# A change to a kernel

A Trainium2 kernel in raw Bass. Each change is traced through the code before it is run; then its result is given, and at the end why.

## The inputs

The reference program's inputs, by name, type and shape:

~~~text
L0_attn_x: float32 [1, 1024, 256]
L0_attn_wq: float32 [2048, 256]
L0_attn_wk: float32 [512, 256]
L0_attn_wv: float32 [512, 256]
L0_attn_wo: float32 [256, 2048]
L0_attn_q_gamma: float32 [128]
L0_attn_k_gamma: float32 [128]
L0_ffn_sw1: float32 [2, 256, 176]
L0_ffn_sb1: float32 [2, 176]
L0_ffn_sw2: float32 [2, 176, 256]
L0_ffn_sb2: float32 [2, 256]
L0_ffn_rw1: float32 [32, 256, 176]
L0_ffn_rb1: float32 [32, 176]
L0_ffn_rw2: float32 [32, 176, 256]
L0_ffn_rb2: float32 [32, 256]
L0_ffn_router_w: float32 [256, 32]
L0_ffn_router_b: float32 [32]
~~~

## The kernel

This version passes the check below. Parts that the changes do not touch are left out, as marked.

~~~python
from contextlib import ExitStack
import concourse.bass as bass
from concourse import mybir
F32 = mybir.dt.float32
F32R = mybir.dt.float32r
U32 = mybir.dt.uint32
ALU = mybir.AluOpType
ACT = mybir.ActivationFunctionType
AX = mybir.AxisListType
P = 128
T, D = 1024, 256
H, KVH, HD = 16, 4, 128
G = H // KVH
NT = T // P
DC = D // P
QB = 512
NB = T // QB
CAP, RMS_EPS, LN_EPS = 50.0, 1e-6, 1e-5
SCALE = HD ** -0.5
NE, NS, HID, TOPK = 32, 2, 176, 6
EROWS = P // NE
NROUTED = HID // EROWS
NSHARED = -(-NS * HID // P)
HEAD_STEPS = (
# ... lines 25 to 30 left out
STEP_WIDTH = (1024, 1024, 512, 1024, 1024)
STEP_MASKS = (((0, 1, 128), (512, 2, 128)), (), ((0, 2, 256),), (), ((0, 1, 128), (512, 2, 128)))
STEP_ADDS = (
# ... lines 34 to 39 left out
NSTEP = len(HEAD_STEPS)
STEPS = G * NSTEP
PAIRS = NB * G
HI_ON_ACT = (1, 3)
HALF = NT // NB
LOOP_START = 10
def last_step(p):
    return NSTEP * (p // NB) + (2, 4)[p % NB]
def pairs(n, lag, end):
    return [p for p in range(NB * end // NSTEP) if last_step(p) + lag == n]
def q_heads(n, lead, end):
    return [j for j in range(2, end // NSTEP) if NSTEP * j - lead == n]
def q_halves(n, leads, end):
    return [(j, b) for b in range(NB) for j in q_heads(n, leads[b], end)]
OUT_UNITS = [(b, d) for b in range(NB) for d in range(DC)]
OUT_STEP = 25
LOOP, LAST = 2 * STEPS, STEPS
def slots(uses):
    return {u: (i % 2, uses[i - 2] if i >= 2 else None) for i, u in enumerate(uses)}
def step_uses(n, end):
    uses = []
    if OUT_STEP <= n < OUT_STEP + len(OUT_UNITS):
        uses.append(("out", n - OUT_STEP))
    if n + 2 < end:
        uses.append(("scores", n + 2))
    uses += [("q", j) for j in q_heads(n, 10, end)]
    return uses
FIRST_USES = [u for k in range(KVH) for u in (("q", k - KVH), ("v", k))] + [("q", 0), ("q", 1), ("scores", 0), ("scores", 1)]
PLAN_FIRST = slots(FIRST_USES + [u for n in range(LOOP_START) for u in step_uses(n, LOOP)])
CARRIED = [("scores", LOOP_START), ("scores", LOOP_START + 1)]
PLAN_LOOP = slots(CARRIED + [u for n in range(LOOP_START, LOOP_START + STEPS) for u in step_uses(n, LOOP)])
PLAN_LAST = slots(CARRIED + [u for n in range(LOOP_START, LOOP_START + STEPS) for u in step_uses(n, LAST)])
for u in CARRIED:
    assert PLAN_FIRST[u][0] == PLAN_LOOP[u][0] == PLAN_LOOP[u[0], u[1] + STEPS][0]
class Signal:
    def __init__(self, sem, per_round=1, credit=0, unit=1):
        self.sem, self.per_round, self.credit, self.unit = sem, per_round, credit, unit
    def value(self, g, n):
        return g * (self.per_round * self.unit) + (n + 1 + self.credit) * self.unit
def f32(ap):
    return ap.bitcast(F32)
def split3(stat_hi, stat_lo, move_hi, move_lo):
    return ((stat_hi, move_hi), (stat_lo, move_hi), (stat_hi, move_lo))
ADDS = [(h, i, a) for h in range(LOOP // NSTEP) for i in range(NSTEP) for a in STEP_ADDS[i]]
def last_add(n):
    return max(k for k, (h, i, _) in enumerate(ADDS) if NSTEP * h + i == n)
def attention(nc, kept, dram):
    resT, ident, minus_half = kept["resT"], kept["ident"], kept["minus_half"]
    with ExitStack() as ctx:
        def sb(name, shape, dt=F32):
            return ctx.enter_context(nc.sbuf_tensor(name, shape, dt))
        def signal(name, per_round=1, credit=0, unit=1):
            return Signal(ctx.enter_context(nc.semaphore(name)), per_round, credit, unit)
# ... lines 93 to 95 left out
        wo_raw = sb("wo_raw", [P, G, D])
        wo_hi, wo_lo = sb("wo_hi", [P, G, D], F32R), sb("wo_lo", [P, G, D], F32R)
        gammas = sb("gammas", [P, 2])
        ones = sb("ones", [P, 1])
        causal = sb("causal", [P, 2, P])
        q_square = sb("q_square", [P, T])
        q_raw = sb("q_raw", [P, T])
        q_var = sb("q_var", [P, NB, HALF])
        q_rinv = sb("q_rinv", [P, NB, HALF])
        q_norm = sb("q_norm", [P, NB, QB])
        qT_hi, qT_lo = sb("qT_hi", [P, 2, T], F32R), sb("qT_lo", [P, 2, T], F32R)
# ... lines 107 to 111 left out
        prob = sb("prob", [P, 2, 1024])
        prob_hi, prob_lo = sb("prob_hi", [P, 2, 1024], F32R), sb("prob_lo", [P, 2, 1024], F32R)
        prob_sum = sb("prob_sum", [P, 2, NB, QB])
        inv_sum = sb("inv_sum", [P, NB, HALF])
        o_raw = sb("o_raw", [P, NB, QB])
        o_norm = sb("o_norm", [P, NB, QB])
        oT_hi, oT_lo = sb("oT_hi", [P, G, T], F32R), sb("oT_lo", [P, G, T], F32R)
# ... lines 119 to 121 left out
        psum = ctx.enter_context(nc.psum_tensor("psum_attn", [P, 8, 512], F32))
        slot = [psum[:, 2 * s:2 * s + 2, :].rearrange("p b c -> p (b c)") for s in range(2)]
        o_ps = [psum[:, 4 + b, :] for b in range(NB)]
        x_ps = [psum[:, 6 + b, :] for b in range(NB)]
        def norm_ps(j, b):
            return (o_ps if j in (1, -1, -3) else x_ps)[b]
        def square_of(j):
            return prob[:, 0, :] if j in (1, -1, -3) else q_square[:]
        def raw_of(j):
            return prob[:, 1, :] if j in (1, -1, -3) else q_raw[:]
# ... lines 132 to 136 left out
        consts = signal("consts")
# ... lines 138 to 143 left out
        q_projected = signal("q_projected", G, credit=KVH)
        q_squared = signal("q_squared", G, credit=KVH)
        q_copied = signal("q_copied", G, credit=KVH)
        q_summed = signal("q_summed", NB * G, credit=NB * KVH)
        q_var_done = signal("q_var_done", NB * G, credit=NB * KVH)
        q_rinv_done = signal("q_rinv_done", NB * G, credit=NB * KVH)
        q_spread = signal("q_spread", NB * G, credit=NB * KVH)
        q_normed = signal("q_normed", NB * G, credit=NB * KVH)
        q_hi_done = signal("q_hi_done", NB * G)
        q_split = signal("q_split", NB * G)
# ... lines 154 to 161 left out
        prob_split = signal("prob_split", STEPS)
        added = signal("added", len(ADDS) // 2)
        weighted = signal("weighted", STEPS)
        sums_done = signal("sums_done", PAIRS)
        inv_done = signal("inv_done", PAIRS)
        spread = signal("spread", PAIRS)
        o_copied = signal("o_copied", PAIRS)
        o_normed = signal("o_normed", PAIRS)
        o_hi_done = signal("o_hi_done", PAIRS)
        o_split = signal("o_split", PAIRS)
        out_projected = signal("out_projected", len(OUT_UNITS))
        res_added = signal("res_added", len(OUT_UNITS))
        def hi_event(n):
            h, i = divmod(n, NSTEP)
            if i in HI_ON_ACT:
                return hi_act, h * len(HI_ON_ACT) + HI_ON_ACT.index(i)
            rest = [j for j in range(NSTEP) if j not in HI_ON_ACT]
            return hi_dve, h * len(rest) + rest.index(i)
        def mask_event(n):
            return 3 * (n // NSTEP) + (n % NSTEP) // 2
        def q_dst(j, b):
            return k_norm[:, j + KVH, b * QB:(b + 1) * QB] if j < 0 else q_norm[:, b, :]
        block = ctx.enter_context(nc.Block())
        @block.sync
        def _(sp):
            sp.dma_start(resT[:], dram["xT"]).then_inc(x_in.sem, 16)
            for n in range(2):
                sp.dma_start(wkv_raw[n], dram["wkv"][n]).then_inc(wkv_in[n].sem, 16)
            sp.dma_start(gammas[:], dram["gammas"]).then_inc(gammas_in.sem, 16)
            sp.dma_start(wq_raw[:], dram["wq"][0]).then_inc(wq_in.sem, 16)
            with sp.Fori(0, KVH - 1) as g:
                sp.wait_ge(wo_split.sem, wo_split.value(g, -1))
                sp.dma_start(wo_raw[:], dram["wo"][g]).then_inc(wo_in.sem, 16)
                sp.wait_ge(wq_split.sem, wq_split.value(g, 0))
                sp.dma_start(wq_raw[:], dram["wq"][g + 1]).then_inc(wq_in.sem, 16)
            sp.wait_ge(wo_split.sem, wo_split.value(KVH - 1, -1))
            sp.dma_start(wo_raw[:], dram["wo"][KVH - 1]).then_inc(wo_in.sem, 16)
        @block.gpsimd
        def _(pool):
            nc.gpsimd.memset(ones[:], 1.0).then_inc(consts.sem, 1)
            nc.gpsimd.memset(minus_half[:], -0.5).then_inc(consts.sem, 1)
            nc.gpsimd.memset(ident[:], 0.0).then_inc(consts.sem, 1)
            nc.gpsimd.memset(causal[:], 1.0).then_inc(consts.sem, 1)
            pool.wait_ge(consts.sem, consts.value(0, 3))
            nc.gpsimd.affine_select(out=ident[:], in_=ident[:], compare_op=ALU.not_equal, fill=1.0, base=0,
                                    pattern=[[-1, P]], channel_multiplier=1).then_inc(consts.sem, 1)
            nc.gpsimd.affine_select(out=causal[:], in_=causal[:], compare_op=ALU.is_ge, fill=0.0, base=0,
                                    pattern=[[0, 2], [1, P]], channel_multiplier=-1).then_inc(consts.sem, 1)
            pool.wait_ge(consts.sem, consts.value(0, 5))
            def inverse_rms(g, j, b):
                pool.wait_ge(q_var_done.sem, q_var_done.value(g, NB * j + b))
                nc.gpsimd.tensor_tensor(q_rinv[:, b, :], q_var[:, b, :], minus_half[:, 0:HALF],
                                        ALU.pow).then_inc(q_rinv_done.sem, 1)
            def step(g, n, end):
                if n < end and STEP_MASKS[n % NSTEP]:
                    pool.wait_ge(exp_done.sem, exp_done.value(g, n))
                    for first, blocks, stride in STEP_MASKS[n % NSTEP]:
                        part = prob[:, n % 2, first:first + blocks * stride].rearrange(
                            "p (b c) -> p b c", b=blocks)[:, :, 0:P]
                        last = nc.gpsimd.tensor_tensor(part, part, causal[:, 0:blocks, :], ALU.mult)
                    last.then_inc(masked.sem, 1)
                for j, b in q_halves(n, (7, 5), end):
                    inverse_rms(g, j, b)
            for j in range(-KVH, 2):
                for b in range(NB):
                    inverse_rms(0, j, b)
            for n in range(LOOP_START):
                step(0, n, LOOP)
            with pool.Fori(0, KVH - 1) as g:
                for n in range(LOOP_START, LOOP_START + STEPS):
                    step(g, n, LOOP)
            for n in range(LOOP_START, LOOP_START + STEPS):
                step(KVH - 1, n, LAST)
        @block.scalar
        def _(act):
# ... lines 237 to 241 left out
            def wq_hi_half(g, r):
                act.wait_ge(wq_in.sem, wq_in.value(g, r))
                if r > 0:
                    act.wait_ge(q_projected.sem, q_projected.value(g, G * r - 1))
                nc.scalar.activation(wq_hi[:], wq_raw[:], ACT.Copy).then_inc(wq_hi_done.sem, 1)
            def k_hi(g, r, b):
                cols = slice(b * QB, (b + 1) * QB)
                src = k_norm[:, r, cols] if isinstance(g, int) and g == 0 and r == 0 else k_norm[:, bass.ds(g + r, 1), cols]
                nc.scalar.activation(kT_hi[:, cols], src, ACT.Copy).then_inc(k_hi_done.sem, 1)
            def v_hi_half(g, r, b):
                tiles = slice(b * HALF, (b + 1) * HALF)
                src = v_all[:, r, tiles, :] if isinstance(g, int) and g == 0 and r == 0 else v_all[:, bass.ds(g + r, 1), tiles, :]
                nc.scalar.activation(v_hi[:, tiles, :], src, ACT.Copy).then_inc(v_hi_done.sem, 1)
            def leave_slot(g, j, plan):
                s, _ = plan["q", j]
                act.wait_ge(q_projected.sem, q_projected.value(g, j))
                before = j - 2 if j < 2 else j - 1
                if before >= -KVH:
                    act.wait_ge(q_summed.sem, q_summed.value(g, NB * before + NB - 1))
                nc.scalar.activation(square_of(j), slot[s], ACT.Square).then_inc(q_squared.sem, 1)
                if before >= -KVH:
                    act.wait_ge(q_normed.sem, q_normed.value(g, NB * before + NB - 1))
                gamma = gammas[:, 1:2] if j < 0 else gammas[:, 0:1]
                nc.scalar.activation(raw_of(j), slot[s], ACT.Copy, scale=gamma).then_inc(q_copied.sem, 1)
            def q_hi(g, j, b):
                act.wait_ge(q_normed.sem, q_normed.value(g, NB * j + b))
                nc.scalar.activation(qT_hi[:, j % 2, b * QB:(b + 1) * QB], q_norm[:, b, :],
                                     ACT.Copy).then_inc(q_hi_done.sem, 1)
            def step(g, n, end, plan):
                if n == LOOP_START and end == LOOP:
                    wq_hi_half(g, 1)
                for j in q_heads(n, 7, end):
                    leave_slot(g, j, plan)
                if n < end:
                    s, w = n % 2, STEP_WIDTH[n % NSTEP]
                    act.wait_ge(scored.sem, scored.value(g, n))
                    nc.scalar.activation(capped[:, s, 0:w], slot[plan["scores", n][0]][:, 0:w], ACT.Tanh,
                                         scale=SCALE / CAP).then_inc(tanh_done.sem, 1)
                    act.wait_ge(tanh_done.sem, tanh_done.value(g, n))
                    if n >= 2:
                        act.wait_ge(added.sem, added.value(g, last_add(n - 2)))
                    nc.scalar.activation(prob[:, s, 0:w], capped[:, s, 0:w], ACT.Exp,
                                         scale=CAP).then_inc(exp_done.sem, 1)
                    if n % NSTEP in HI_ON_ACT:
                        act.wait_ge(exp_done.sem, exp_done.value(g, n))
                        if n >= 2:
                            act.wait_ge(weighted.sem, weighted.value(g, n - 2))
                        nc.scalar.activation(prob_hi[:, s, 0:w], prob[:, s, 0:w], ACT.Copy).then_inc(hi_act.sem, 1)
                if n in (STEPS - 2, STEPS - 1) and end == LOOP:
                    k_hi(g, 1, n - (STEPS - 2))
                if n in (STEPS, STEPS + 1) and end == LOOP:
                    act.wait_ge(weighted.sem, weighted.value(g, n - 2))
                    v_hi_half(g, 1, n - STEPS)
                for p in pairs(n, 2, end):
                    act.wait_ge(weighted.sem, weighted.value(g, last_step(p)))
                    if p >= NB:
                        act.wait_ge(o_normed.sem, o_normed.value(g, p - NB))
                    nc.scalar.activation(o_raw[:, p % NB, :], o_ps[p % NB], ACT.Copy).then_inc(o_copied.sem, 1)
                for j, b in q_halves(n, (4, 2), end):
                    q_hi(g, j, b)
                for p in pairs(n, 6, end):
                    h, b = divmod(p, NB)
                    act.wait_ge(o_normed.sem, o_normed.value(g, p))
                    if p >= PAIRS:
                        act.wait_ge(out_projected.sem, out_projected.value(g, DC * b + DC - 1))
                    nc.scalar.activation(oT_hi[:, h % G, b * QB:(b + 1) * QB], o_norm[:, b, :],
                                         ACT.Copy).then_inc(o_hi_done.sem, 1)
                if n == LOOP_START + 2:
                    act.wait_ge(wo_in.sem, wo_in.value(g, 0))
                    nc.scalar.activation(wo_hi[:], wo_raw[:], ACT.Copy).then_inc(wo_hi_done.sem, 1)
# ... lines 312 to 339 left out
        def _(dve):
            dve.sem_inc(wo_split.sem, 1)
            def lo(out, whole, hi):
                return nc.vector.tensor_tensor(out, whole, f32(hi), ALU.subtract)
            dve.wait_ge(wkv_in[0].sem, wkv_in[0].value(0, 0))
            nc.vector.tensor_copy(wkv_hi[0], wkv_raw[0]).then_inc(wkv_hi_done[0].sem, 1)
            dve.wait_ge(wkv_hi_done[0].sem, wkv_hi_done[0].value(0, 0))
            lo(wkv_lo[0], wkv_raw[0], wkv_hi[0]).then_inc(wkv_split[0].sem, 1)
            dve.wait_ge(x_hi_done.sem, x_hi_done.value(0, 0))
            lo(xT_lo[:], resT[:], xT_hi[:]).then_inc(x_lo_done.sem, 1)
            dve.wait_ge(wkv_hi_done[1].sem, wkv_hi_done[1].value(0, 0))
            lo(wkv_lo[1], wkv_raw[1], wkv_hi[1]).then_inc(wkv_split[1].sem, 1)
            def wq_lo_half(g, r):
                dve.wait_ge(wq_hi_done.sem, wq_hi_done.value(g, r))
                lo(wq_lo[:], wq_raw[:], wq_hi[:]).then_inc(wq_split.sem, 1)
            def k_lo(g, r, b):
                cols = slice(b * QB, (b + 1) * QB)
                src = k_norm[:, r, cols] if isinstance(g, int) and g == 0 and r == 0 else k_norm[:, bass.ds(g + r, 1), cols]
                dve.wait_ge(k_hi_done.sem, k_hi_done.value(g, NB * r + b))
                lo(kT_lo[:, cols], src, kT_hi[:, cols]).then_inc(k_split.sem, 1)
            def v_lo_half(g, r, b):
                tiles = slice(b * HALF, (b + 1) * HALF)
                src = v_all[:, r, tiles, :] if isinstance(g, int) and g == 0 and r == 0 else v_all[:, bass.ds(g + r, 1), tiles, :]
                dve.wait_ge(v_hi_done.sem, v_hi_done.value(g, NB * r + b))
                lo(v_lo[:, tiles, :], src, v_hi[:, tiles, :]).then_inc(v_split.sem, 1)
            def mean_square(g, j, b):
                dve.wait_ge(q_summed.sem, q_summed.value(g, NB * j + b))
                if j > -KVH:
                    dve.wait_ge(q_rinv_done.sem, q_rinv_done.value(g, NB * (j - 1) + b))
                nc.vector.tensor_scalar(q_var[:, b, :], norm_ps(j, b)[:, 0:HALF], 1.0 / HD, RMS_EPS, ALU.mult,
                                        ALU.add).then_inc(q_var_done.sem, 1)
            def normalise_q(g, j, b):
                dve.wait_ge(q_spread.sem, q_spread.value(g, NB * j + b))
                dve.wait_ge(q_copied.sem, q_copied.value(g, j))
                nc.vector.tensor_tensor(q_dst(j, b), raw_of(j)[:, b * QB:(b + 1) * QB], norm_ps(j, b),
                                        ALU.mult).then_inc(q_normed.sem, 1)
            def q_lo(g, j, b):
                dve.wait_ge(q_hi_done.sem, q_hi_done.value(g, NB * j + b))
                cols = slice(b * QB, (b + 1) * QB)
                lo(qT_lo[:, j % 2, cols], q_norm[:, b, :], qT_hi[:, j % 2, cols]).then_inc(q_split.sem, 1)
            def step(g, n, end, plan):
                if n == LOOP_START and end == LOOP:
                    wq_lo_half(g, 1)
                for p in pairs(n, 5, end):
                    b = p % NB
                    dve.wait_ge(spread.sem, spread.value(g, p))
                    dve.wait_ge(o_copied.sem, o_copied.value(g, p))
                    if p >= NB:
                        dve.wait_ge(o_hi_done.sem, o_hi_done.value(g, p - NB))
                    nc.vector.tensor_tensor(o_norm[:, b, :], o_raw[:, b, :], x_ps[b], ALU.mult).then_inc(o_normed.sem, 1)
                h, i = divmod(n, NSTEP)
                s, w = n % 2, STEP_WIDTH[i]
                if n < end:
# ... lines 393 to 399 left out
                    dve.wait_ge(hi_done.sem, hi_done.value(g, event))
                    lo(prob_lo[:, s, 0:w], prob[:, s, 0:w], prob_hi[:, s, 0:w]).then_inc(prob_split.sem, 1)
                if n in (STEPS - 2, STEPS - 1) and end == LOOP:
                    k_lo(g, 1, n - (STEPS - 2))
                if OUT_STEP < n <= OUT_STEP + len(OUT_UNITS):
# ... lines 405 to 408 left out
                    nc.vector.tensor_tensor(resT[:, d, cols], resT[:, d, cols], slot[plan["out", u][0]][:, 0:QB],
                                            ALU.add).then_inc(res_added.sem, 1)
                for j, b in q_halves(n, (6, 4), end):
                    normalise_q(g, j, b)
                for j, b in q_halves(n, (7, 5), end):
                    mean_square(g, j, b)
                if n < end:
                    for k, (head, at, (b, (c0, c1), first, second)) in enumerate(ADDS):
# ... lines 417 to 422 left out
                            add = nc.vector.tensor_tensor(to, to, one, ALU.add)
                        else:
                            if h >= 2:
                                dve.wait_ge(sums_done.sem, sums_done.value(g, NB * (h - 2) + b))
                            if second == "copy":
                                add = nc.vector.tensor_copy(to, one)
                            else:
                                add = nc.vector.tensor_tensor(to, one, prob[:, s, second:second + c1 - c0], ALU.add)
                        add.then_inc(added.sem, 1)
                for p in pairs(n, 3, end):
                    dve.wait_ge(sums_done.sem, sums_done.value(g, p))
                    nc.vector.reciprocal(inv_sum[:, p % NB, :], x_ps[p % NB][:, 0:HALF]).then_inc(inv_done.sem, 1)
                for j, b in q_halves(n, (3, 2), end):
                    q_lo(g, j, b)
                for p in pairs(n, 7, end):
                    h, b = divmod(p, NB)
                    cols = slice(b * QB, (b + 1) * QB)
                    dve.wait_ge(o_hi_done.sem, o_hi_done.value(g, p))
                    lo(oT_lo[:, h % G, cols], o_norm[:, b, :], oT_hi[:, h % G, cols]).then_inc(o_split.sem, 1)
                if n in (STEPS, STEPS + 1) and end == LOOP:
                    v_lo_half(g, 1, n - STEPS)
                if n == LOOP_START + 3:
                    dve.wait_ge(wo_hi_done.sem, wo_hi_done.value(g, 0))
                    lo(wo_lo[:], wo_raw[:], wo_hi[:]).then_inc(wo_split.sem, 1)
            for j in range(-KVH, 2):
                for b in range(NB):
                    mean_square(0, j, b)
                if j == -KVH:
                    wq_lo_half(0, 0)
                for b in range(NB):
                    normalise_q(0, j, b)
                    if j >= 0:
                        q_lo(0, j, b)
                if j == -1:
                    for b in range(NB):
                        k_lo(0, 0, b)
# ... lines 459 to 465 left out
                step(KVH - 1, n, LAST, PLAN_LAST)
        @block.tensor
        def _(pe):
            pe.wait_ge(consts.sem, consts.value(0, 5))
            pe.wait_ge(x_lo_done.sem, x_lo_done.value(0, 0))
            def accumulate(out, passes, first=True, final=True):
                for j, (stationary, moving) in enumerate(passes):
                    mm = nc.tensor.matmul(out, stationary, moving, start=first and j == 0,
                                          stop=final and j == len(passes) - 1, skip_group_check=True)
                return mm
            def take_slot(g, use, plan):
                s, before = plan[use]
                if before is not None:
                    kind, i = before
                    if kind == "scores":
                        pe.wait_ge(tanh_done.sem, tanh_done.value(g, i))
                    elif kind == "q":
                        pe.wait_ge(q_copied.sem, q_copied.value(g, i))
                    elif kind == "v":
                        pe.wait_ge(v_copied.sem, v_copied.value(g, i))
                    else:
                        pe.wait_ge(res_added.sem, res_added.value(g, i))
                return slot[s]
            def project_q(g, j, plan):
# ... lines 490 to 496 left out
                for b in range(NB):
                    cols = slice(b * QB, (b + 1) * QB)
                    mm = accumulate(out[:, cols], [x for c in range(DC) for x in split3(
                        w_hi[:, c, head], w_lo[:, c, head], xT_hi[:, c, cols], xT_lo[:, c, cols])])
                mm.then_inc(q_projected.sem, 1)
            def project_v(i):
                out = take_slot(0, ("v", i), PLAN_FIRST)
                pe.wait_ge(wkv_split[1].sem, wkv_split[1].value(0, 0))
                for t in range(2):
                    tok = slice((2 * i + t) * P, (2 * i + t + 1) * P)
                    mm = accumulate(out[:, t * 512:(t + 1) * 512], [x for c in range(DC) for x in split3(
                        xT_hi[:, c, tok], xT_lo[:, c, tok], wkv_hi[1][:, c, :], wkv_lo[1][:, c, :])])
                mm.then_inc(v_projected.sem, 1)
            def sum_squares(g, j, b):
                pe.wait_ge(q_squared.sem, q_squared.value(g, j))
                if j >= 3:
                    pe.wait_ge(o_normed.sem, o_normed.value(g, NB * (j - 3) + b))
                elif j > 1 - KVH:
                    pe.wait_ge(q_normed.sem, q_normed.value(g, NB * (j - 2) + b))
                for i in range(HALF):
                    tok = slice(b * QB + i * P, b * QB + (i + 1) * P)
                    mm = nc.tensor.matmul(norm_ps(j, b)[:, i:i + 1], square_of(j)[:, tok], ones[:, 0:1], start=True, stop=True)
                mm.then_inc(q_summed.sem, 1)
            def spread_columns(out, columns):
                for i in range(HALF):
                    mm = nc.tensor.transpose(out[:, i * P:(i + 1) * P], columns[:, i:i + 1].broadcast_to([P, P]), ident[:])
                return mm
            def spread_rms(g, j, b):
                pe.wait_ge(q_rinv_done.sem, q_rinv_done.value(g, NB * j + b))
                spread_columns(norm_ps(j, b), q_rinv[:, b, :]).then_inc(q_spread.sem, 1)
            def score(g, n, plan):
                h, i = divmod(n, NSTEP)
                out = take_slot(g, ("scores", n), plan)
                pe.wait_ge(q_split.sem, q_split.value(g, NB * h + (i >= 1)))
                if h % G == 0 and i in (0, 2):
                    pe.wait_ge(k_split.sem, k_split.value(g, NB * (h // G) + (i == 2)))
                for b, kt, col, w in HEAD_STEPS[i]:
                    keys = slice(kt * P, (kt + 1) * P)
                    queries = slice((b + 1) * QB - w, (b + 1) * QB)
                    mm = accumulate(out[:, col:col + w], split3(
                        kT_hi[:, keys], kT_lo[:, keys], qT_hi[:, h % 2, queries], qT_lo[:, h % 2, queries]))
                mm.then_inc(scored.sem, 1)
            def weigh(g, n):
                h, i = divmod(n, NSTEP)
# ... lines 541 to 544 left out
                for b, kt, col, w in HEAD_STEPS[i]:
# ... lines 546 to 551 left out
                    mm = accumulate(o_ps[b][:, QB - w:QB], split3(
                        v_hi[:, kt, :], v_lo[:, kt, :], prob_hi[:, s, col:col + w], prob_lo[:, s, col:col + w]),
                        first=kt == 0, final=n == last_step(p))
                mm.then_inc(weighted.sem, 1)
            def sum_keys(g, p, end):
                h, b = divmod(p, NB)
                pe.wait_ge(added.sem, added.value(g, last_add(last_step(p))))
                if h + 2 < end // NSTEP:
                    pe.wait_ge(q_normed.sem, q_normed.value(g, NB * (h + 2) + b))
                elif p >= NB:
                    pe.wait_ge(o_normed.sem, o_normed.value(g, p - NB))
                for i in range(HALF):
                    mm = nc.tensor.matmul(x_ps[b][:, i:i + 1], prob_sum[:, h % 2, b, i * P:(i + 1) * P], ones[:, 0:1],
                                          start=True, stop=True)
                mm.then_inc(sums_done.sem, 1)
            def project_out(g, u, plan):
                b, d = OUT_UNITS[u]
                out = take_slot(g, ("out", u), plan)
                pe.wait_ge(wo_split.sem, wo_split.value(g, 0))
                pe.wait_ge(o_split.sem, o_split.value(g, NB * (G - 1) + b))
                cols, feats = slice(b * QB, (b + 1) * QB), slice(d * P, (d + 1) * P)
                accumulate(out[:, 0:QB], [x for h in range(G) for x in split3(
                    wo_hi[:, h, feats], wo_lo[:, h, feats], oT_hi[:, h, cols], oT_lo[:, h, cols])]
                ).then_inc(out_projected.sem, 1)
            def step(g, n, end, plan):
                for kind, i in step_uses(n, end):
                    if kind == "out":
                        project_out(g, i, plan)
                    elif kind == "scores":
                        score(g, i, plan)
                    else:
                        project_q(g, i, plan)
                for j, b in q_halves(n, (7, 5), end):
                    spread_rms(g, j, b)
                for p in pairs(n, 2, end):
                    sum_keys(g, p, end)
                if n < end:
                    weigh(g, n)
                for j, b in q_halves(n, (9, 7), end):
                    sum_squares(g, j, b)
                for p in pairs(n, 3, end):
                    pe.wait_ge(inv_done.sem, inv_done.value(g, p))
                    spread_columns(x_ps[p % NB], inv_sum[:, p % NB, :]).then_inc(spread.sem, 1)
            for j in range(-KVH, 3):
                if j < 2:
# ... lines 597 to 615 left out
def experts(nc, kept, dram):
    resT, ident, minus_half = kept["resT"], kept["ident"], kept["minus_half"]
    NSTEPS = NSHARED + 1 + NROUTED
    GATES = NSHARED
    FIRST, LAST = GATES + 3, NSTEPS - 2
    ROUNDS = (LAST - FIRST) // 2
    assert FIRST % 2 == 0 and (LAST - FIRST) % 2 == 0
    def w1_tile(step):
        assert step != GATES
        return step - 1 if step > GATES else step
    def w1_load(step):
        return sum(1 for x in range(step % 2, step, 2) if x != GATES)
    with ExitStack() as ctx:
        def sb(name, shape, dt=F32):
            return ctx.enter_context(nc.sbuf_tensor(name, shape, dt))
        def signal(name, per_round=1, credit=0, unit=1):
            return Signal(ctx.enter_context(nc.semaphore(name)), per_round, credit, unit)
# ... lines 633 to 668 left out
        psum = ctx.enter_context(nc.psum_tensor("psum_moe", [P, 8, 512], F32))
# ... lines 670 to 705 left out
        def _(sp):
            def load(g, step):
                s = step % 2
                if step != GATES:
                    if step >= 2:
                        before = step - 2 if step - 2 != GATES else step - 4
                        sp.wait_ge(w1_split.sem, w1_split.value(g, w1_tile(before)))
                    sp.dma_start(w1_raw[:, s], dram["w1"][2 * g + w1_tile(step)]).then_inc(w1_in[s].sem, 16)
                if step >= 2:
                    sp.wait_ge(w2_split.sem, w2_split.value(g, step - 2))
                sp.dma_start(w2_raw[:, s], dram["w2"][2 * g + step]).then_inc(w2_in[s].sem, 16)
            load(0, 0)
            load(0, 1)
            for to, of in ((router, "router"), (router_b, "router_b"), (b1, "b1"), (shared_b2, "shared_b2")):
                sp.dma_start(to[:], dram[of]).then_inc(small_in.sem, 16)
            for step in range(2, FIRST):
                load(0, step)
            with sp.Fori(0, ROUNDS) as g:
                load(g, FIRST)
                load(g, FIRST + 1)
            for step in range(LAST, NSTEPS):
                load(0, step)
            out = dram["out"].rearrange("(i p) d -> p i d", p=P)
            for b in range(NB):
                tiles = slice(b * HALF, (b + 1) * HALF)
                sp.wait_ge(normed.sem, normed.value(1, (b + 1) * HALF - 1))
                sp.dma_start(out[:, tiles, :], result[:, tiles, :]).then_inc(stored.sem, 16)
            sp.wait_ge(stored.sem, stored.value(0, NB - 1))
        @block.gpsimd
        def _(pool):
            nc.gpsimd.iota(expert_id[:], pattern=[[1, NE]], base=0, channel_multiplier=0,
                           allow_small_or_imprecise_dtypes=True).then_inc(expert_id_done.sem, 1)
            for k in range(2):
                pool.wait_ge(norm_var.sem, norm_var.value(k, 0))
                nc.gpsimd.tensor_tensor(rstd[:, k, :], var_eps[:, k, :], minus_half[:],
                                        ALU.pow).then_inc(norm_rstd.sem, 1)
        @block.scalar
        def _(act):
            for u in range(NB * DC):
                b, d = divmod(u, DC)
                cols = slice(b * QB, (b + 1) * QB)
                turned = slot[b][:, d * QB:(d + 1) * QB]
                act.wait_ge(x1_turned.sem, x1_turned.value(0, u))
                nc.scalar.activation(x1T_hi[:, d, cols], turned, ACT.Copy).then_inc(x1_hi_done.sem, 1)
                nc.scalar.activation(x1T[:, d, cols], turned, ACT.Copy).then_inc(x1_copied.sem, 1)
            act.wait_ge(small_in.sem, small_in.value(0, 3))
            def relu(g, step):
                s = step % 2
                act.wait_ge(upped.sem, upped.value(g, step))
                if step >= 2:
                    act.wait_ge(gate_done.sem, gate_done.value(g, step - 2))
                if step == GATES:
                    nc.scalar.activation(gatesT[:], slot[s], ACT.Copy).then_inc(relu_done.sem, 1)
                else:
                    t = w1_tile(step) if step < FIRST or step >= LAST + 1 else bass.ds(2 * g + w1_tile(step), 1)
                    bias = b1[:, t:t + 1] if isinstance(t, int) else b1[:, t]
                    nc.scalar.activation(hidden[:, s, :], slot[s], ACT.Relu, bias=bias).then_inc(relu_done.sem, 1)
            def hi(g, step):
                s = step % 2
                act.wait_ge(gate_done.sem, gate_done.value(g, step))
                if step >= 2:
                    act.wait_ge(downed.sem, downed.value(g, step - 2))
                nc.scalar.activation(h_hi[:, s, :], gated[:, s, :], ACT.Copy).then_inc(h_hi_done.sem, 1)
            relu(0, 0)
            for step in range(FIRST - 1):
                relu(0, step + 1)
                hi(0, step)
                if step == 0:
                    act.wait_ge(below_max_done.sem, below_max_done.value(0, 0))
                    nc.scalar.activation(weight[:], below_max[:], ACT.Exp).then_inc(weight_done.sem, 1)
            with act.Fori(0, ROUNDS) as g:
                for step in (FIRST, FIRST + 1):
                    relu(g, step)
                    hi(g, step - 1)
            for step in range(LAST, NSTEPS):
                relu(0, step)
                hi(0, step - 1)
            hi(0, NSTEPS - 1)
        @block.vector
        def _(dve):
            def statistics(k):
                for i in range(NT):
                    dve.wait_ge(norm_turned.sem, norm_turned.value(k, i | 1))
                    nc.vector.bn_stats(stats[:, k, i, :], norm_in[k][:, i, :]).then_inc(norm_stats.sem, 1)
                for i in range(NT):
                    dve.wait_ge(norm_stats.sem, norm_stats.value(k, i))
                    nc.vector.bn_aggr(mean_var[:, k, i, :], stats[:, k, i, :]).then_inc(norm_mean.sem, 1)
                dve.wait_ge(norm_mean.sem, norm_mean.value(k, NT - 1))
                nc.vector.tensor_scalar(var_eps[:, k, :], mean_var[:, k, :, 1], LN_EPS, None,
                                        ALU.add).then_inc(norm_var.sem, 1)
            def normalise(k, to):
                dve.wait_ge(norm_rstd.sem, norm_rstd.value(k, 0))
                for i in range(NT):
                    nc.vector.tensor_scalar(to[:, i, :], norm_in[k][:, i, :], mean_var[:, k, i, 0:1],
                                            rstd[:, k, i:i + 1], ALU.subtract, ALU.mult).then_inc(normed.sem, 1)
            def split_w1(g, step):
                s = step % 2
                t = w1_tile(step)
                dve.wait_ge(w1_in[s].sem, w1_in[s].value(g, w1_load(step)))
                if step >= 2:
                    dve.wait_ge(upped.sem, upped.value(g, step - 2))
                nc.vector.tensor_copy(w1_hi[:, s], w1_raw[:, s]).then_inc(w1_hi_done.sem, 1)
                dve.wait_ge(w1_hi_done.sem, w1_hi_done.value(g, t))
                nc.vector.tensor_tensor(w1_lo[:, s], w1_raw[:, s], f32(w1_hi[:, s]), ALU.subtract).then_inc(w1_split.sem, 1)
            def split_w2(g, step):
                s = step % 2
                dve.wait_ge(w2_in[s].sem, w2_in[s].value(g, step // 2))
                if step >= 2:
                    dve.wait_ge(downed.sem, downed.value(g, step - 2))
                nc.vector.tensor_copy(w2_hi[:, s], w2_raw[:, s]).then_inc(w2_hi_done.sem, 1)
                dve.wait_ge(w2_hi_done.sem, w2_hi_done.value(g, step))
                nc.vector.tensor_tensor(w2_lo[:, s], w2_raw[:, s], f32(w2_hi[:, s]), ALU.subtract).then_inc(w2_split.sem, 1)
# ... lines 818 to 900 left out
            def turn_for_norm(k, src, i):
                tok = slice(i * P, (i + 1) * P)
                for d in range(DC):
                    mm = nc.tensor.transpose(norm_in[k][:, i, d * P:(d + 1) * P], src[:, d, tok], ident[:])
                mm.then_inc(norm_turned.sem, 1)
# ... lines 906 to 928 left out
            def down(g, step):
                s = step % 2
                pe.wait_ge(h_split.sem, h_split.value(g, step))
                for d in range(DC):
                    feats = slice(d * P, (d + 1) * P)
                    for b in range(NB):
                        cols = slice(b * QB, (b + 1) * QB)
                        for j, (stationary, moving) in enumerate(split3(
                                w2_hi[:, s, feats], w2_lo[:, s, feats], h_hi[:, s, cols], h_lo[:, s, cols])):
                            mm = nc.tensor.matmul(yT[d][b], stationary, moving, start=step == 0 and j == 0,
                                                  stop=step == NSTEPS - 1 and j == 2, skip_group_check=True)
                mm.then_inc(downed.sem, 1)
# ... lines 941 to 976 left out
def layer(nc, dram):
    with ExitStack() as ctx:
        kept = {
            "resT": ctx.enter_context(nc.sbuf_tensor("resT", [P, DC, T], F32)),
            "ident": ctx.enter_context(nc.sbuf_tensor("ident", [P, P], F32)),
            "minus_half": ctx.enter_context(nc.sbuf_tensor("minus_half", [P, NT], F32)),
        }
        attention(nc, kept, dram)
        experts(nc, kept, dram)
# ... lines 986 to 989 left out
    def by_round(w, rounds):
        return w.T.reshape(DC, P, rounds, -1).transpose(2, 1, 0, 3)
# ... lines 992 to 1012 left out
def kernel(**inputs):
# ... lines 1014 to 1018 left out
    for name, a in laid_out(inputs).items():
        arrays[f"in_{name}"] = np.ascontiguousarray(a)
        dram[name] = nc.dram_tensor(f"in_{name}", a.shape, F32, kind="ExternalInput").ap()
    dram["out"] = nc.dram_tensor("out_x", (T, D), F32, kind="ExternalOutput").ap()
# ... lines 1023 to 1026 left out
~~~

## The check

Each version is built for the chip and then run in the instruction-level simulator with its race detector on. The run must end, and the outputs must be finite and agree with the reference within bounds. A version can fail by a data race, a semaphore race, a deadlock, NaN or inf, wrong values, a read of memory that it has not written, or a refusal by the build. The simulator fills memory that was never written with NaN and refuses most reads of bytes that still belong to an earlier tile.

## Change 1, to the kernel above

~~~diff
--- before.py
+++ after.py
@@ -96,10 +96,10 @@
         wo_raw = sb("wo_raw", [P, G, D])
         wo_hi, wo_lo = sb("wo_hi", [P, G, D], F32R), sb("wo_lo", [P, G, D], F32R)
         gammas = sb("gammas", [P, 2])
-        ones = sb("ones", [P, 1])
         causal = sb("causal", [P, 2, P])
         q_square = sb("q_square", [P, T])
         q_raw = sb("q_raw", [P, T])
+        q_sum = sb("q_sum", [P, NB, HALF])
         q_var = sb("q_var", [P, NB, HALF])
         q_rinv = sb("q_rinv", [P, NB, HALF])
         q_norm = sb("q_norm", [P, NB, QB])
@@ -112,6 +112,7 @@
         prob = sb("prob", [P, 2, 1024])
         prob_hi, prob_lo = sb("prob_hi", [P, 2, 1024], F32R), sb("prob_lo", [P, 2, 1024], F32R)
         prob_sum = sb("prob_sum", [P, 2, NB, QB])
+        key_sum = sb("key_sum", [P, NB, HALF])
         inv_sum = sb("inv_sum", [P, NB, HALF])
         o_raw = sb("o_raw", [P, NB, QB])
         o_norm = sb("o_norm", [P, NB, QB])
@@ -144,6 +145,7 @@
         q_projected = signal("q_projected", G, credit=KVH)
         q_squared = signal("q_squared", G, credit=KVH)
         q_copied = signal("q_copied", G, credit=KVH)
+        q_turned = signal("q_turned", NB * G, credit=NB * KVH)
         q_summed = signal("q_summed", NB * G, credit=NB * KVH)
         q_var_done = signal("q_var_done", NB * G, credit=NB * KVH)
         q_rinv_done = signal("q_rinv_done", NB * G, credit=NB * KVH)
@@ -162,6 +164,7 @@
         prob_split = signal("prob_split", STEPS)
         added = signal("added", len(ADDS) // 2)
         weighted = signal("weighted", STEPS)
+        sums_turned = signal("sums_turned", PAIRS)
         sums_done = signal("sums_done", PAIRS)
         inv_done = signal("inv_done", PAIRS)
         spread = signal("spread", PAIRS)
@@ -198,20 +201,25 @@
             sp.dma_start(wo_raw[:], dram["wo"][KVH - 1]).then_inc(wo_in.sem, 16)
         @block.gpsimd
         def _(pool):
-            nc.gpsimd.memset(ones[:], 1.0).then_inc(consts.sem, 1)
             nc.gpsimd.memset(minus_half[:], -0.5).then_inc(consts.sem, 1)
             nc.gpsimd.memset(ident[:], 0.0).then_inc(consts.sem, 1)
             nc.gpsimd.memset(causal[:], 1.0).then_inc(consts.sem, 1)
-            pool.wait_ge(consts.sem, consts.value(0, 3))
+            pool.wait_ge(consts.sem, consts.value(0, 2))
             nc.gpsimd.affine_select(out=ident[:], in_=ident[:], compare_op=ALU.not_equal, fill=1.0, base=0,
                                     pattern=[[-1, P]], channel_multiplier=1).then_inc(consts.sem, 1)
             nc.gpsimd.affine_select(out=causal[:], in_=causal[:], compare_op=ALU.is_ge, fill=0.0, base=0,
                                     pattern=[[0, 2], [1, P]], channel_multiplier=-1).then_inc(consts.sem, 1)
-            pool.wait_ge(consts.sem, consts.value(0, 5))
+            pool.wait_ge(consts.sem, consts.value(0, 4))
             def inverse_rms(g, j, b):
                 pool.wait_ge(q_var_done.sem, q_var_done.value(g, NB * j + b))
                 nc.gpsimd.tensor_tensor(q_rinv[:, b, :], q_var[:, b, :], minus_half[:, 0:HALF],
                                         ALU.pow).then_inc(q_rinv_done.sem, 1)
+            def lo(out, whole, hi):
+                return nc.gpsimd.tensor_tensor(out, whole, f32(hi), ALU.subtract)
+            def q_lo(g, j, b):
+                pool.wait_ge(q_hi_done.sem, q_hi_done.value(g, NB * j + b))
+                cols = slice(b * QB, (b + 1) * QB)
+                lo(qT_lo[:, j % 2, cols], q_norm[:, b, :], qT_hi[:, j % 2, cols]).then_inc(q_split.sem, 1)
             def step(g, n, end):
                 if n < end and STEP_MASKS[n % NSTEP]:
                     pool.wait_ge(exp_done.sem, exp_done.value(g, n))
@@ -222,9 +230,19 @@
                     last.then_inc(masked.sem, 1)
                 for j, b in q_halves(n, (7, 5), end):
                     inverse_rms(g, j, b)
+                for j, b in q_halves(n, (3, 2), end):
+                    q_lo(g, j, b)
+                for p in pairs(n, 7, end):
+                    h, b = divmod(p, NB)
+                    cols = slice(b * QB, (b + 1) * QB)
+                    pool.wait_ge(o_hi_done.sem, o_hi_done.value(g, p))
+                    lo(oT_lo[:, h % G, cols], o_norm[:, b, :], oT_hi[:, h % G, cols]).then_inc(o_split.sem, 1)
             for j in range(-KVH, 2):
                 for b in range(NB):
                     inverse_rms(0, j, b)
+            for j in range(2):
+                for b in range(NB):
+                    q_lo(0, j, b)
             for n in range(LOOP_START):
                 step(0, n, LOOP)
             with pool.Fori(0, KVH - 1) as g:
@@ -257,7 +275,7 @@
                 act.wait_ge(q_projected.sem, q_projected.value(g, j))
                 before = j - 2 if j < 2 else j - 1
                 if before >= -KVH:
-                    act.wait_ge(q_summed.sem, q_summed.value(g, NB * before + NB - 1))
+                    act.wait_ge(q_turned.sem, q_turned.value(g, NB * before + NB - 1))
                 nc.scalar.activation(square_of(j), slot[s], ACT.Square).then_inc(q_squared.sem, 1)
                 if before >= -KVH:
                     act.wait_ge(q_normed.sem, q_normed.value(g, NB * before + NB - 1))
@@ -363,20 +381,21 @@
                 dve.wait_ge(v_hi_done.sem, v_hi_done.value(g, NB * r + b))
                 lo(v_lo[:, tiles, :], src, v_hi[:, tiles, :]).then_inc(v_split.sem, 1)
             def mean_square(g, j, b):
-                dve.wait_ge(q_summed.sem, q_summed.value(g, NB * j + b))
+                dve.wait_ge(q_turned.sem, q_turned.value(g, NB * j + b))
                 if j > -KVH:
                     dve.wait_ge(q_rinv_done.sem, q_rinv_done.value(g, NB * (j - 1) + b))
-                nc.vector.tensor_scalar(q_var[:, b, :], norm_ps(j, b)[:, 0:HALF], 1.0 / HD, RMS_EPS, ALU.mult,
+                nc.vector.tensor_reduce(q_sum[:, b, :], norm_ps(j, b).rearrange("p (i c) -> p i c", i=HALF), AX.X,
+                                        ALU.add).then_inc(q_summed.sem, 1)
+                dve.wait_ge(q_summed.sem, q_summed.value(g, NB * j + b))
+                nc.vector.tensor_scalar(q_var[:, b, :], q_sum[:, b, :], 1.0 / HD, RMS_EPS, ALU.mult,
                                         ALU.add).then_inc(q_var_done.sem, 1)
             def normalise_q(g, j, b):
                 dve.wait_ge(q_spread.sem, q_spread.value(g, NB * j + b))
                 dve.wait_ge(q_copied.sem, q_copied.value(g, j))
+                if j > 0:
+                    dve.wait_ge(q_split.sem, q_split.value(g, NB * (j - 1) + b))
                 nc.vector.tensor_tensor(q_dst(j, b), raw_of(j)[:, b * QB:(b + 1) * QB], norm_ps(j, b),
                                         ALU.mult).then_inc(q_normed.sem, 1)
-            def q_lo(g, j, b):
-                dve.wait_ge(q_hi_done.sem, q_hi_done.value(g, NB * j + b))
-                cols = slice(b * QB, (b + 1) * QB)
-                lo(qT_lo[:, j % 2, cols], q_norm[:, b, :], qT_hi[:, j % 2, cols]).then_inc(q_split.sem, 1)
             def step(g, n, end, plan):
                 if n == LOOP_START and end == LOOP:
                     wq_lo_half(g, 1)
@@ -385,7 +404,7 @@
                     dve.wait_ge(spread.sem, spread.value(g, p))
                     dve.wait_ge(o_copied.sem, o_copied.value(g, p))
                     if p >= NB:
-                        dve.wait_ge(o_hi_done.sem, o_hi_done.value(g, p - NB))
+                        dve.wait_ge(o_split.sem, o_split.value(g, p - NB))
                     nc.vector.tensor_tensor(o_norm[:, b, :], o_raw[:, b, :], x_ps[b], ALU.mult).then_inc(o_normed.sem, 1)
                 h, i = divmod(n, NSTEP)
                 s, w = n % 2, STEP_WIDTH[i]
@@ -423,22 +442,18 @@
                             add = nc.vector.tensor_tensor(to, to, one, ALU.add)
                         else:
                             if h >= 2:
-                                dve.wait_ge(sums_done.sem, sums_done.value(g, NB * (h - 2) + b))
+                                dve.wait_ge(sums_turned.sem, sums_turned.value(g, NB * (h - 2) + b))
                             if second == "copy":
                                 add = nc.vector.tensor_copy(to, one)
                             else:
                                 add = nc.vector.tensor_tensor(to, one, prob[:, s, second:second + c1 - c0], ALU.add)
                         add.then_inc(added.sem, 1)
                 for p in pairs(n, 3, end):
+                    dve.wait_ge(sums_turned.sem, sums_turned.value(g, p))
+                    nc.vector.tensor_reduce(key_sum[:, p % NB, :], x_ps[p % NB].rearrange("p (i c) -> p i c", i=HALF),
+                                            AX.X, ALU.add).then_inc(sums_done.sem, 1)
                     dve.wait_ge(sums_done.sem, sums_done.value(g, p))
-                    nc.vector.reciprocal(inv_sum[:, p % NB, :], x_ps[p % NB][:, 0:HALF]).then_inc(inv_done.sem, 1)
-                for j, b in q_halves(n, (3, 2), end):
-                    q_lo(g, j, b)
-                for p in pairs(n, 7, end):
-                    h, b = divmod(p, NB)
-                    cols = slice(b * QB, (b + 1) * QB)
-                    dve.wait_ge(o_hi_done.sem, o_hi_done.value(g, p))
-                    lo(oT_lo[:, h % G, cols], o_norm[:, b, :], oT_hi[:, h % G, cols]).then_inc(o_split.sem, 1)
+                    nc.vector.reciprocal(inv_sum[:, p % NB, :], key_sum[:, p % NB, :]).then_inc(inv_done.sem, 1)
                 if n in (STEPS, STEPS + 1) and end == LOOP:
                     v_lo_half(g, 1, n - STEPS)
                 if n == LOOP_START + 3:
@@ -451,8 +466,6 @@
                     wq_lo_half(0, 0)
                 for b in range(NB):
                     normalise_q(0, j, b)
-                    if j >= 0:
-                        q_lo(0, j, b)
                 if j == -1:
                     for b in range(NB):
                         k_lo(0, 0, b)
@@ -466,7 +479,7 @@
                 step(KVH - 1, n, LAST, PLAN_LAST)
         @block.tensor
         def _(pe):
-            pe.wait_ge(consts.sem, consts.value(0, 5))
+            pe.wait_ge(consts.sem, consts.value(0, 4))
             pe.wait_ge(x_lo_done.sem, x_lo_done.value(0, 0))
             def accumulate(out, passes, first=True, final=True):
                 for j, (stationary, moving) in enumerate(passes):
@@ -513,10 +526,11 @@
                     pe.wait_ge(o_normed.sem, o_normed.value(g, NB * (j - 3) + b))
                 elif j > 1 - KVH:
                     pe.wait_ge(q_normed.sem, q_normed.value(g, NB * (j - 2) + b))
+                turn(norm_ps(j, b), square_of(j)[:, b * QB:(b + 1) * QB]).then_inc(q_turned.sem, 1)
+            def turn(out, rows):
                 for i in range(HALF):
-                    tok = slice(b * QB + i * P, b * QB + (i + 1) * P)
-                    mm = nc.tensor.matmul(norm_ps(j, b)[:, i:i + 1], square_of(j)[:, tok], ones[:, 0:1], start=True, stop=True)
-                mm.then_inc(q_summed.sem, 1)
+                    mm = nc.tensor.transpose(out[:, i * P:(i + 1) * P], rows[:, i * P:(i + 1) * P], ident[:])
+                return mm
             def spread_columns(out, columns):
                 for i in range(HALF):
                     mm = nc.tensor.transpose(out[:, i * P:(i + 1) * P], columns[:, i:i + 1].broadcast_to([P, P]), ident[:])
@@ -560,10 +574,7 @@
                     pe.wait_ge(q_normed.sem, q_normed.value(g, NB * (h + 2) + b))
                 elif p >= NB:
                     pe.wait_ge(o_normed.sem, o_normed.value(g, p - NB))
-                for i in range(HALF):
-                    mm = nc.tensor.matmul(x_ps[b][:, i:i + 1], prob_sum[:, h % 2, b, i * P:(i + 1) * P], ones[:, 0:1],
-                                          start=True, stop=True)
-                mm.then_inc(sums_done.sem, 1)
+                turn(x_ps[b], prob_sum[:, h % 2, b, :]).then_inc(sums_turned.sem, 1)
             def project_out(g, u, plan):
                 b, d = OUT_UNITS[u]
                 out = take_slot(g, ("out", u), plan)
~~~

### Trace

1. Hunks in order.
- SBUF: `ones` [P,1] goes; `q_sum` [P,2,4] and `key_sum` [P,2,4] come, 32 bytes a partition each.
- Semaphores: `q_turned` (credit 8) and `sums_turned` are added.
- Pool: one memset goes; `consts` indices 3/5 become 2/4; `lo`, `q_lo` and the `oT_lo` subtraction arrive; prologue `q_lo` for j=0,1.
- ACT: `leave_slot` waits on `q_turned`.
- DVE: `mean_square` becomes reduce plus scale; `normalise_q` waits on `q_split` of j-1; `o_norm` waits on `o_split`; `prob_sum` waits on `sums_turned`; reduce into `key_sum` precedes the reciprocal; the two subtractions leave.
- PE: `consts` index 4; ones-matmuls become `turn` transposes over whole banks of `norm_ps` and `x_ps`.

2. `consts`. Three memsets give 3, and `consts.value(0, 2)` is 3. Two affine_selects give 5, and `consts.value(0, 4)` is 5 in Pool and PE. Every increment is Pool's and the first wait needs all three memsets, so no other increments can meet it. No printed line still reads `ones`.

3. Does the transposed sum give the same numbers? `square_of(j)` is [HD, tokens]. Transposing `rows[:, i*P:(i+1)*P]` gives [128 tokens, 128 features] in columns i*128 onward. The view `"p (i c) -> p i c"` with i=4 has c=128, and reducing X yields [P,4], matching `q_sum[:, b, :]`. `prob_sum` is [keys, queries], so turning it and summing gives a sum over keys for each query. `out` of 512 fp32 fills exactly one 2 KiB bank. Each transpose writes its own 128 columns and nothing accumulates. Shapes and meaning agree.

4. Are the banks free for the wider write? For j=-4 and -3 there is no earlier user in the bank among the heads. j=0 uses `x_ps` and waits for `q_normed` of j=-2; j=1 uses `o_ps` and waits for -1; j=2 waits for 0; j=3 waits for `o_normed` of p=0+b. Each awaited event is DVE's last read of that same bank, and that covers whole banks. DVE then waits `q_turned`, reduces, increments `q_summed`, waits for it, and increments `q_var_done`; Pool increments `q_rinv_done`; only then does `spread_rms` write the bank. In `sum_keys`, the printed `q_normed(h+2)` or `o_normed(p-NB)` wait precedes `turn`, and `spread_columns` waits `inv_done`, which follows the reduce. The Trainium skill's PSUM page asks for ordering by bank and quadrant; these waits provide it.

5. Same-engine hazards on DVE. The skill's Vector page says the pipeline flush does not make a read-after-write safe. `q_sum` is read after `dve.wait_ge(q_summed.sem, ...)`, and `key_sum` after `sums_done`, both for the same index. Overwriting `q_sum` for j needs the scale of j-1 finished: `q_rinv_done` of j-1 is awaited first, and it follows `q_var_done`. Overwriting `key_sum` for p needs the reciprocal of p-2 finished: DVE waited `spread(p-2)` at step last_step(p-2)+5 = last_step(p), before last_step(p)+3. That closes it, and `inv_sum` by the same line.

6. Could `q_norm` be overwritten while Pool reads it? For j=0 no earlier head wrote it, since j<0 goes to `k_norm`. For j=1 DVE waits `q_split.value(g, b)`, i.e. 1 and 2. j=3 waits values 5 and 6. Pool increments in order (0,0),(0,1),(1,0),(1,1), then j=2 at steps 7 and 8, j=3 at 12 and 13. Pool's `q_lo` waited `q_hi_done`, so ACT's read of `q_norm` is covered too.

7. Are the `qT_lo` and `oT_lo` targets free? `q_lo` of j overwrites head j-2, whose last score is 5j-6. ACT's `q_hi` for b=0 runs in step 5j-4 after `scored(5j-4)`; Pool waits its `q_hi_done`, so PE's reads are past. For `oT_lo`, at p=8 ACT waits `out_projected` (DC*b+1) before `oT_hi`, and Pool waits `o_hi_done`. Readers wait `q_split` and `o_split`, now incremented only by Pool in the printed code.

8. `o_norm`. DVE writes p after `o_split(p-NB)`; Pool raises it at step last_step(p)+2, DVE needs it at last_step(p)+5. That increment follows `o_hi_done`, so both readers are done.

9. Prologue deadlock? Pool runs all `inverse_rms` for j=-4..1, then `q_lo(0,0,b)`. DVE's `normalise_q(0,1,b)` waits on `q_lo(0,0,b)`, which Pool reaches only after `inverse_rms(0,1,1)`. That needs `mean_square(0,1,1)`, which DVE issues before `normalise_q(0,1,0)`: both b loops of `mean_square` come first. `mean_square(0,1,b)` needs `q_turned` for j=1, which needs `q_squared(1)` and `q_normed(-1)`, none from a split. No cycle in the printed lines. ACT's prologue is left out; since DVE formerly did `q_lo` of 0 before `mean_square` of 1, its `q_hi(0)` could not depend on j=1's statistics.

10. Steady-state deadlock? Pool in step n first masks (after `exp_done(n)`), then `inverse_rms` (DVE step n), `q_lo` (ACT steps 5j-4 and 5j-2, Pool 5j-3 and 5j-2), then `oT_lo` (ACT one step earlier). DVE wants the moved Pool results two or more steps old: `normalise_q` at 5j-6 and 5j-4 wants Pool 5j-8 and 5j-7. PE's `project_out` at step 25 needs `o_split(6)`, Pool step 24; that step masks after `exp_done(24)`, whose scores PE issued in step 22. Unit 2 at step 27 needs `o_split(7)`, Pool step 26, and scores 25 and 26 were issued at 23 and 24. Progress holds.

11. Round counts. Loop steps 10..29 give Pool `q_lo` for j=3..6, 8 increments = NB*G, and `oT_lo` for p=1..8, 8 = PAIRS; p=0 falls at step 9. The tail with end=20 gives j=3 and p=1..7. `q_turned` mirrors the old PE `q_summed` counts with the same credit, and `sums_turned` the old PE `sums_done` counts, so `leave_slot` and `prob_sum` wait for the same PE reads.

12. Waits removed from DVE. The wait on `q_hi_done` is inherited through `q_split`, that on `o_hi_done` through `o_split`. `k_lo`, `v_lo_half` and wo_lo carry their own `*_hi_done` waits.

13. Operand legality. Pool's new operands `q_norm`, `qT_hi`, `qT_lo`, `o_norm`, `oT_hi`, `oT_lo` are all SBUF; no PSUM reaches GpSimd. Each core reads its own partitions, already awaited by semaphore. An F32R output on Pool is not discussed by the Trainium skill. DVE's reduce has one PSUM input along the free axis, fp32. `turn` is defined after `sum_squares` but in the same scope before any printed call.

14. Weighing: no printed line breaks. The riskiest new access is DVE's rewrite of `q_norm` against Pool's moved read, closed by `dve.wait_ge(q_split.sem, q_split.value(g, NB * (j - 1) + b))`. The forecast is a pass; some doubt remains over left-out prologue lines.

Verdict before the run: it passes the check (chance of passing: 84 in 100).

### Result

The version passed the check.

## Why change 1 passed

A near version failed with a data race:

~~~text
RaceCondition: Single-core race (core 0)
WRITE(o_norm) without proper synchronization with prior op READ(o_norm) which is Pool instruction #192, but this WRITE is only synchronized with Pool instructions through #191.
Prior Instruction I-338 :  PL TensorTensor wait:S[o_hi_done]>=29 out=[dt.float32r@oT_lo_set+2048:[[4096, 128], [1, 512]]] in=[dt.float32@o_norm_set:[[1024, 128], [1, 512]], dt.float32@oT_hi_set+2048:[[4096, 128], [1, 512]]] op=AluOpType.subtract  update:S[o_split]++1
[cut]
~~~

From that version to this one (the hunks that bear on the fault; 12 others are left out):

~~~diff
--- before.py
+++ after.py
@@ -400,5 +405,5 @@
                     dve.wait_ge(o_copied.sem, o_copied.value(g, p))
                     if p >= NB:
-                        dve.wait_ge(o_hi_done.sem, o_hi_done.value(g, p - NB))
+                        dve.wait_ge(o_split.sem, o_split.value(g, p - NB))
                     nc.vector.tensor_tensor(o_norm[:, b, :], o_raw[:, b, :], x_ps[b], ALU.mult).then_inc(o_normed.sem, 1)
                 h, i = divmod(n, NSTEP)
~~~

The easiest place to break is the `oT_lo` subtraction moved from DVE to Pool. Pool now reads `o_norm[:, b, :]`, and DVE rewrites that half two pairs later. The line that holds is `dve.wait_ge(o_split.sem, o_split.value(g, p - NB))`, since `o_split` is raised by Pool's read itself.

The near version waited on `o_hi_done` there, which proves only that ACT's copy has ended. Its message names Pool #192 reading `o_norm` with `o_hi_done>=29`. As 3*8+4+1 is 29 and `oT_lo` offset 2048 is h=2, b=0, this is round 3, p=4. The writer is cut from the message; likely it is DVE's product for p=6, which awaited that same value. Pool reads p=4 in step 19 and DVE writes p=6 in step 22, but step numbers order nothing across engines. In the last round no mask follows step 19, as `n < end` fails at 20.

In the kernel before the change DVE did this read itself, ahead of the write. The rule, from the code and message: the writer's waits must prove that every reader on another engine has ended; here `o_split` also covers ACT's read, as Pool raises it only after `o_hi_done`. The other near-diff hunks are not printed; they are left out as not bearing on the fault.

The trace in hindsight. Step 8 decided it: the `o_norm` write follows `o_split(p-NB)`, raised at last_step(p)+2 and needed at last_step(p)+5; both numbers recount. Step 14 called the `q_norm` rewrite the riskiest access; the near run shows the `o_norm` rewrite failing when its wait is weaker, and step 8 had closed that one. Steps 9 and 10 rest partly on left-out prologue and `step` lines; the pass settles their deadlock doubts for the simulator. It also settles there that Pool's float32r output in step 13 is accepted by the build. A run on the chip: not run.

To carry over. When a read is moved to another engine, check each later overwrite of its source: it must wait on the moved reader's own semaphore or on one raised only after that read, since a wait on that reader's input or on another reader no longer covers it.
